# A change to a kernel

A Trainium2 kernel in Tile for eight cores. Each change is traced through the code before it is run; then its result is given, and at the end why.

## The inputs

From the reference program:

~~~python
kernel_name = 'mk_xattn_ffn_d1_seqx_r4_3cdfb0'
~~~

The reference program's inputs, by name, type and shape, before any split over the cores:

~~~text
x: bfloat16 [128, 128, 256]
ctx_1024: bfloat16 [128, 128, 256]
L0_xattn_Wq: bfloat16 [256, 256]
L0_xattn_bq: bfloat16 [256]
L0_xattn_Wk: bfloat16 [256, 256]
L0_xattn_bk: bfloat16 [256]
L0_xattn_Wv: bfloat16 [256, 256]
L0_xattn_bv: bfloat16 [256]
L0_xattn_Wo: bfloat16 [256, 256]
L0_xattn_bo: bfloat16 [256]
L0_ffn_W1: bfloat16 [256, 128]
L0_ffn_b1: bfloat16 [128]
L0_ffn_W2: bfloat16 [128, 8]
L0_ffn_b2: bfloat16 [8]
L0_ffn_expert_W: bfloat16 [8, 256, 256]
L0_ffn_expert_b: bfloat16 [8, 256]
~~~

## The kernel

This version passes the check below.

~~~python
import concourse.tile as tile
import concourse.bass as bass
from concourse import mybir
dt = mybir.dt
F32, F16, BF = dt.float32, dt.float16, dt.bfloat16
A = mybir.AluOpType
AF = mybir.ActivationFunctionType
PSUM = bass.MemoryType.PSUM
DRAM = bass.MemoryType.DRAM
AX = mybir.AxisListType
NG = 8
GS = 2
NT = GS * 128
EPS = 1e-5
def input_shard_spec():
    sh = (("core_a", "core_b", "hbm"), None, None)
    return {"x": sh, "ctx_1024": sh}
def kernel(tc, ins, outs):
    nc = tc.nc
    V, S, P, T = nc.vector, nc.scalar, nc.gpsimd, nc.tensor
    x, ctx, out = ins["x"], ins["ctx_1024"], outs[0]
    W = lambda k: ins[k][:]
    with (
        tc.tile_pool(name="const", bufs=1) as cp,
        tc.tile_pool(name="io", bufs=1) as io,
        tc.tile_pool(name="work", bufs=2) as wk,
        tc.tile_pool(name="ps", bufs=1, space=PSUM) as psp,
        tc.tile_pool(name="dram", bufs=2, space=DRAM) as dp,
    ):
        S.preload_act_table_set("natural_log_exp_and_others")
        BANKS = {"a": 2, "s": 4, "r": 1, "f": 1}
        def ps(shape=(128, 512), d=F32, name="ps", tag="a"):
            return psp.tile(list(shape), d, name=name, tag=tag, bufs=BANKS[tag])
        def xload(eng, src, g, name):
            t = io.tile([128, GS, 256], BF, name=f"{name}{g}")
            eng.dma_start(out=t[:], in_=src[GS * g:GS * g + GS].rearrange("n t d -> t n d"))
            return t
        def wload(eng, key, name):
            t = cp.tile([128, 2, W(key).shape[1]], BF, name=name)
            eng.dma_start(out=t[:], in_=W(key).rearrange("(k p) n -> p k n", p=128))
            return t
        xs, cs = [xload(nc.sync, x, 0, "x")], [xload(nc.scalar, ctx, 0, "c")]
        wk_ = wload(nc.sync, "L0_xattn_Wk", "wk")
        wq = wload(nc.scalar, "L0_xattn_Wq", "wq")
        cols = cp.tile([128, 2, 2], BF, name="cols")
        for i, k in enumerate(("L0_xattn_bq", "L0_xattn_bk")):
            nc.gpsimd.dma_start(out=cols[:, i, :], in_=W(k).rearrange("(h p) -> p h", p=128))
        rows = cp.tile([1, 2, 256], BF, name="rows")
        for i, k in enumerate(("L0_xattn_bv", "L0_xattn_bo")):
            nc.gpsimd.dma_start(out=rows[:, i, :], in_=W(k).rearrange("(o n) -> o n", o=1))
        wv = wload(nc.sync, "L0_xattn_Wv", "wv")
        wo = wload(nc.sync, "L0_xattn_Wo", "wo")
        for g in range(1, 3):
            xs.append(xload(nc.sync, x, g, "x"))
            cs.append(xload(nc.sync, ctx, g, "c"))
        w1 = wload(nc.sync, "L0_ffn_W1", "w1")
        w2 = cp.tile([128, 8], F32, name="w2")
        w2b = cp.tile([128, 8], BF, name="w2b")
        nc.sync.dma_start(out=w2b[:], in_=W("L0_ffn_W2")[:, :])
        b1b = cp.tile([128, 128], BF, name="b1b")
        nc.gpsimd.dma_start(out=b1b[:], in_=W("L0_ffn_b1").partition_broadcast(128))
        b2b = cp.tile([128, 8], BF, name="b2b")
        nc.gpsimd.dma_start(out=b2b[:], in_=W("L0_ffn_b2").partition_broadcast(128))
        eb = cp.tile([16, 256], BF, name="eb")
        V.memset(eb[:], 0.0)
        nc.gpsimd.dma_start(out=eb[0:8], in_=W("L0_ffn_expert_b")[:, :])
        we = cp.tile([128, 2, 8, 256], BF, name="we")
        for k in range(2):
            nc.sync.dma_start(out=we[:, k], in_=W("L0_ffn_expert_W")[:, 128 * k:128 * k + 128, :].rearrange("e p n -> p e n"))
        for g in range(3, NG):
            xs.append(xload(nc.sync, x, g, "x"))
            cs.append(xload(nc.sync, ctx, g, "c"))
        ones = cp.tile([128, 128], F16, name="ones")
        P.memset(ones[:], 1.0)
        idf = cp.tile([128, 128], F16, name="idf")
        P.affine_select(out=idf[:], in_=ones[:], pattern=[[1, 128]], compare_op=A.is_equal, fill=0.0, base=0, channel_multiplier=-1)
        idb = cp.tile([128, 128], BF, name="idb")
        V.tensor_copy(out=idb[:], in_=idf[:])
        rvb = cp.tile([128, 128], BF, name="rvb")
        P.affine_select(out=rvb[:], in_=ones[:], pattern=[[1, 128]], compare_op=A.is_equal, fill=0.0, base=-127, channel_multiplier=1)
        tri = cp.tile([128, 128], F16, name="tri")
        P.affine_select(out=tri[:], in_=ones[:], pattern=[[1, 128]], compare_op=A.is_ge, fill=0.0, base=0, channel_multiplier=-1)
        md0 = cp.tile([128, 64], F16, name="md0")
        P.affine_select(out=md0[0:64], in_=ones[0:64, 0:64], pattern=[[1, 64]], compare_op=A.is_ge, fill=0.0, base=0, channel_multiplier=-1)
        P.affine_select(out=md0[64:128], in_=ones[64:128, 0:64], pattern=[[1, 64]], compare_op=A.is_ge, fill=0.0, base=-63, channel_multiplier=1)
        meo = cp.tile([128, 2], F32, name="meo")
        pidx = cp.tile([128, 1], dt.int32, name="pidx")
        P.iota(pidx[:], pattern=[[0, 1]], base=0, channel_multiplier=1)
        V.tensor_scalar(out=pidx[:], in0=pidx[:], scalar1=16, scalar2=None, op0=A.bitwise_and)
        V.tensor_scalar(out=meo[:, 1:2], in0=pidx[:], scalar1=1.0 / 16, scalar2=None, op0=A.mult)
        V.tensor_scalar(out=meo[:, 0:1], in0=meo[:, 1:2], scalar1=-1.0, scalar2=1.0, op0=A.mult, op1=A.add)
        cen = cp.tile([128, 2, 128], BF, name="cen")
        V.tensor_scalar(out=cen[:, 0, :], in0=idf[:], scalar1=-1.0 / 256, scalar2=None, op0=A.add)
        V.memset(cen[:, 1, :], -1.0 / 256)
        inv256 = cp.tile([128, 2], F16, name="inv256")
        V.memset(inv256[:], 1.0 / 256)
        rev8 = cp.tile([128, 8], F32, name="rev8")
        P.iota(rev8[:], pattern=[[-1, 8]], base=8, channel_multiplier=0, allow_small_or_imprecise_dtypes=True)
        onr = cp.tile([1, NT], BF, name="onr")
        V.memset(onr[:], 1.0)
        epst = cp.tile([128, 1], F32, name="epst")
        V.memset(epst[:], EPS)
        V.tensor_copy(out=w2[:], in_=w2b[:])
        bias = cp.tile([128, 2, 2], F32, name="bias")
        V.tensor_copy(out=bias[:], in_=cols[:])
        bias1 = cp.tile([128, 2, 2], F32, name="bias1")
        V.tensor_scalar(out=bias1[:], in0=bias[:], scalar1=1.0, scalar2=None, op0=A.add)
        vps = []
        for i in range(3):
            vp = cp.tile([128, GS, 8, 64], F16, name=f"vp{i}")
            P.memset(vp[:], 0.0)
            vps.append(vp)
        w1h = cp.tile([128, 2, 128], F16, name="w1h")
        w1l = cp.tile([128, 2, 128], F16, name="w1l")
        wec = cp.tile([128, 2, 8, 256], F16, name="wec")
        def prep_w1():
            pw = ps(name="pw1", tag="f")
            for m in range(2):
                for k in range(2):
                    T.matmul(pw[:, 128 * m:128 * m + 128], lhsT=cen[:, 0 if k == m else 1, :], rhs=w1[:, k, :], start=(k == 0), stop=(k == 1), skip_group_check=True)
            pv = pw[:, 0:256].rearrange("p (k n) -> p k n", k=2)
            yield
            S.activation(w1h[:], pv, AF.Copy)
            V.tensor_tensor(out=w1l[:], in0=pv, in1=w1h[:], op=A.subtract)
        def prep_we():
            for m in range(2):
                for e in range(0, 8, 2):
                    pw = ps(name="pwe", tag="f")
                    for k in range(2):
                        T.matmul(pw[:], lhsT=cen[:, 0 if k == m else 1, :], rhs=we[:, k, e:e + 2, :], start=(k == 0), stop=(k == 1))
                    yield
                    S.activation(wec[:, m, e:e + 2, :], pw[:].rearrange("p (e n) -> p e n", e=2), AF.Copy)
        every = [io.tile([128, 8, GS * 256], BF, name=f"every{g}") for g in range(NG)]
        def store(g):
            ov = out.rearrange("(r g n) t d -> g n t r d", r=8, g=NG)
            ev = every[g][:].rearrange("t r (n d) -> t n r d", n=GS)
            for n in range(GS):
                nc.sync.dma_start(out=ov[g, n], in_=ev[:, n])
        state = [dict() for _ in range(NG)]
        def phase_a(g):
            d = state[g]
            xt, ct = xs[g], cs[g]
            st = wk.tile([128, GS, 6], F32, name="st")
            for n in range(GS):
                V.bn_stats(out=st[:, n, :], in_=xt[:, n, :])
            sm = wk.tile([128, 8, GS], F32, name="sm")
            V.tensor_tensor(out=sm[:, 0], in0=st[:, :, 1], in1=st[:, :, 4], op=A.add)
            V.tensor_tensor(out=sm[:, 1], in0=st[:, :, 1], in1=st[:, :, 4], op=A.subtract)
            V.tensor_tensor(out=sm[:, 2], in0=st[:, :, 2], in1=st[:, :, 5], op=A.add)
            V.tensor_scalar(out=sm[:, 0], in0=sm[:, 0], scalar1=0.5, scalar2=None, op0=A.mult)
            V.tensor_tensor(out=sm[:, 1], in0=sm[:, 1], in1=sm[:, 1], op=A.mult)
            V.scalar_tensor_tensor(out=sm[:, 3], in0=sm[:, 1], scalar=64.0, in1=sm[:, 2], op0=A.mult, op1=A.add)
            S.activation(sm[:, 4], sm[:, 3], AF.Ln, bias=epst[:], scale=1.0 / 256)
            S.activation(sm[:, 5], sm[:, 4], AF.Exp, scale=-0.5)
            xn = wk.tile([128, GS, 256], F16, name="xn")
            for n in range(GS):
                V.tensor_scalar(out=xn[:, n, :], in0=xt[:, n, :], scalar1=sm[:, 0, n:n + 1], scalar2=sm[:, 5, n:n + 1], op0=A.subtract, op1=A.mult)
            yield
            tpc = ps((128, 2, NT), BF, "tpc")
            for n in range(GS):
                for h in range(2):
                    T.transpose(tpc[:, h, 128 * n:128 * n + 128], ct[:, n, 128 * h:128 * h + 128], (rvb if n % 2 else idb)[:])
            cT = wk.tile([128, 2, NT], BF, name="cT")
            S.activation(cT[:], tpc[:], AF.Copy)
            tpx = ps((128, 2, NT), F16, "tpx")
            for n in range(GS):
                for h in range(2):
                    T.transpose(tpx[:, h, 128 * n:128 * n + 128], xn[:, n, 128 * h:128 * h + 128], idf[:])
            xnT = wk.tile([128, 2, NT], F16, name="xnT")
            V.tensor_copy(out=xnT[:], in_=tpx[:])
            qk = wk.tile([128, 4, NT], F16, name="qk")
            for b, src, w in ((1, cT, wk_), (0, xnT, wq)):
                pq = ps((128, 2, NT), F32, name="pq")
                ee = wk.tile([128, 2, NT], F16, name="ee")
                yield
                for h in range(2):
                    for k in range(2):
                        T.matmul(pq[:, h], lhsT=w[:, k, 128 * h:128 * h + 128], rhs=src[:, k, :], start=(k == 0), stop=(k == 1), skip_group_check=True)
                    S.activation(ee[:, h, :], pq[:, h], AF.Exp, bias=bias[:, b, h:h + 1])
                V.tensor_scalar(out=ee[:], in0=ee[:], scalar1=1.0, scalar2=None, op0=A.min)
                for h in range(2):
                    V.scalar_tensor_tensor(out=qk[:, 2 - 2 * b + h, :], in0=pq[:, h], scalar=bias1[:, b, h:h + 1], in1=ee[:, h, :], op0=A.add, op1=A.max)
            d.update(qk=qk)
            yield
            vp = vps[g % 3]
            pv = ps(name="pv")
            for n in range(GS):
                o = pv[:, 256 * n:256 * n + 256]
                for k in range(2):
                    T.matmul(o, lhsT=cT[:, k, 128 * n:128 * n + 128], rhs=wv[:, k, :], start=(k == 0), stop=False, skip_group_check=True)
                T.matmul(o, lhsT=onr[:, 0:128], rhs=rows[:, 0, :], start=False, stop=True, skip_group_check=True)
            pvv = pv[:].rearrange("p (n r e d) -> p n r e d", n=2, e=2, d=16)
            for e in range(2):
                S.activation(vp[:, :, :, 48 * e:48 * e + 16], pvv[:, :, :, e, :], AF.Copy)
            qp = qk[:, 2:4, :]
            qeo = wk.tile([128, 2, 2, NT], F16, name="qeo")
            for e in range(2):
                V.tensor_scalar(out=qeo[:, :, e, :], in0=qp, scalar1=meo[:, e:e + 1], scalar2=None, op0=A.mult)
            yield
            tpq = ps((128, GS, 256), F16, "tpq")
            for n in range(GS):
                for h in range(2):
                    T.transpose(tpq[:, n, 128 * h:128 * h + 128], qk[:, 2 + h, 128 * n:128 * n + 128], idf[:])
            qn = wk.tile([128, GS, 256], F16, name="qn")
            V.tensor_copy(out=qn[:], in_=tpq[:])
            yield
            rz = wk.tile([128, 2, NT], F32, name="rz")
            pz = ps((128, 2, NT), F32, name="pz")
            for h in range(2):
                for n in range(GS):
                    T.matmul(pz[:, h, 128 * n:128 * n + 128], lhsT=qn[:, n, 128 * h:128 * h + 128], rhs=tri[:], start=True, stop=True, skip_group_check=True)
            S.activation(rz[:], pz[:], AF.Ln)
            S.activation(rz[:], rz[:], AF.Exp, scale=-1.0)
            d.update(xt=xt, vp=vp, qk=qk, qeo=qeo, rz=rz)
        def phase_b(g):
            d = state[g]
            xt = d["xt"]
            vp = d["vp"]
            qk = d["qk"]
            qeo = d["qeo"]
            rz = d["rz"]
            sa = wk.tile([128, 4, 2, 2, 2, 64], F16, name="sa")
            sd = wk.tile([128, 4, 2, 2, 64], F16, name="sd")
            pa = [ps(name=f"pa{r}", tag="s") for r in range(4)]
            for n in range(GS):
                for h in range(2):
                    for r in range(4):
                        q0 = 32 * r
                        T.matmul(
                            pa[r][:, 256 * n + 128 * h:256 * n + 128 * h + 128],
                            lhsT=qk[q0:q0 + 32, h, 128 * n:128 * n + 128],
                            rhs=qeo[q0:q0 + 32, h, :, 128 * n + 64:128 * n + 128],
                            start=True, stop=True, tile_position=(q0, 0), skip_group_check=True)
            for r in range(4):
                S.activation(sa[:, r].rearrange("p m h e t -> p (m h e t)"), pa[r][:], AF.Copy)
            for rr in range(0, 4, 2):
                for m in range(2):
                    vv = sa[:, rr:rr + 2, m].rearrange("p r h e t -> p r (h e) t")
                    if m == 0:
                        P.affine_select(out=vv, in_=vv, pattern=[[0, 2], [0, 4], [1, 64]], compare_op=A.is_ge, fill=0.0, base=64, channel_multiplier=-1)
                    else:
                        P.affine_select(out=vv, in_=vv, pattern=[[0, 2], [0, 4], [1, 64]], compare_op=A.is_ge, fill=0.0, base=-63, channel_multiplier=1)
            yield
            pd = [ps(name=f"pd{r}", tag="s") for r in range(4)]
            for n in range(GS):
                bp = 64 * n
                for h in range(2):
                    for r in range(4):
                        q0 = 32 * r
                        T.matmul(
                            pd[r][bp:bp + 64, 128 * h:128 * h + 128],
                            lhsT=qk[q0:q0 + 32, h, 128 * n + bp:128 * n + bp + 64],
                            rhs=qeo[q0:q0 + 32, h, :, 128 * n:128 * n + 64],
                            start=True, stop=True, tile_position=(q0, bp), skip_group_check=True)
            for r in range(4):
                S.activation(sd[:, r].rearrange("p h e t -> p (h e t)"), pd[r][:, 0:256], AF.Copy)
            for n in range(GS):
                v = sd[64 * n:64 * n + 64].rearrange("p r h e t -> p (r h e) t")
                P.affine_select(out=v, in_=v, pattern=[[0, 16], [1, 64]], compare_op=A.is_ge, fill=0.0, base=-63 * n, channel_multiplier=2 * n - 1)
            yield
            oT = wk.tile([128, 2, GS, 128], F16, name="oT")
            av = [ps(name=f"av{i}", tag="s") for i in range(2)]
            for n in range(GS):
                for h in range(2):
                    for e in range(2):
                        for r in range(4):
                            T.matmul(
                                av[n][32 * r:32 * r + 32, 128 * h + 64:128 * h + 128],
                                lhsT=vp[:, n, 4 * h + r, 32 * e:32 * e + 32],
                                rhs=sa[:, r, n, h, e, :],
                                start=(e == 0), stop=(e == 1), tile_position=(0, 32 * r), skip_group_check=True)
            yield
            for h in range(2):
                for e in range(2):
                    for n in range(2):
                        bp = 64 * n
                        for r in range(4):
                            T.matmul(
                                av[n][32 * r:32 * r + 32, 128 * h:128 * h + 64],
                                lhsT=vp[bp:bp + 64, n, 4 * h + r, 32 * e:32 * e + 32],
                                rhs=sd[bp:bp + 64, r, h, e, :],
                                start=(e == 0), stop=(e == 1), tile_position=(bp, 32 * r), skip_group_check=True)
            for n in range(GS):
                zv = rz[:].rearrange("p h (n t) -> p h n t", t=128)[:, :, n, :]
                V.tensor_tensor(out=oT[:, :, n, :], in0=av[n][:, 0:256].rearrange("p (h t) -> p h t", h=2), in1=zv, op=A.mult)
            yield
            x1 = ps((128, 2, NT), F32, name="x1", tag="r")
            for h in range(2):
                for k in range(2):
                    T.matmul(x1[:, h], lhsT=wo[:, k, 128 * h:128 * h + 128], rhs=oT[:, k].rearrange("p n t -> p (n t)"), start=(k == 0), stop=False, skip_group_check=True)
                T.matmul(x1[:, h], lhsT=rows[:, 1, 128 * h:128 * h + 128], rhs=onr[:], start=False, stop=False, skip_group_check=True)
                for n in range(GS):
                    T.matmul(x1[:, h, 128 * n:128 * n + 128], lhsT=xt[:, n, 128 * h:128 * h + 128], rhs=idb[:], start=False, stop=(n == GS - 1), skip_group_check=True)
            x1h = wk.tile([128, 2, NT], F16, name="x1h", bufs=3)
            x1l = wk.tile([128, 2, NT], F16, name="x1l")
            sq = wk.tile([128, 2, NT], BF, name="sq")
            S.activation(x1h[:], x1[:], AF.Copy)
            S.activation(sq[:], x1[:], AF.Square)
            V.tensor_tensor(out=x1l[:], in0=x1[:], in1=x1h[:], op=A.subtract)
            d.update(x1h=x1h, x1l=x1l, sq=sq)
        def phase_r(g):
            d = state[g]
            x1h = d["x1h"]
            x1l = d["x1l"]
            sq = d["sq"]
            pst = ps(name="pst", tag="r")
            for n in range(GS):
                for j, src in enumerate((x1h, sq)):
                    for k in range(2):
                        T.matmul(pst[:, 2 * n + j:2 * n + j + 1], lhsT=src[:, k, 128 * n:128 * n + 128], rhs=inv256[:, 0:1], start=(k == 0), stop=(k == 1), skip_group_check=True)
            s2 = wk.tile([128, 6, GS], F32, name="s2")
            ms = wk.tile([128, GS, 2], F32, name="ms")
            V.tensor_copy(out=ms[:], in_=pst[:, 0:2 * GS].rearrange("p (n j) -> p n j", j=2))
            V.tensor_tensor(out=s2[:, 0], in0=ms[:, :, 0], in1=ms[:, :, 0], op=A.mult)
            V.tensor_tensor(out=s2[:, 1], in0=ms[:, :, 1], in1=s2[:, 0], op=A.subtract)
            V.tensor_scalar(out=s2[:, 1], in0=s2[:, 1], scalar1=0.0, scalar2=None, op0=A.max)
            S.activation(s2[:, 2], s2[:, 1], AF.Ln, bias=epst[:])
            S.activation(s2[:, 3], s2[:, 2], AF.Exp, scale=0.5)
            S.activation(s2[:, 4], s2[:, 2], AF.Exp, scale=-0.5)
            dg = wk.tile([128, GS, 128], F16, name="dg")
            for n in range(GS):
                V.tensor_scalar(out=dg[:, n, :], in0=idf[:], scalar1=s2[:, 3, n:n + 1], scalar2=None, op0=A.mult)
            yield
            pz1 = ps((128, NT), F32, name="pz1", tag="r")
            for i, (w, src) in enumerate(((w1h, x1h), (w1l, x1h), (w1h, x1l))):
                for k in range(2):
                    T.matmul(pz1[:], lhsT=w[:, k, :], rhs=src[:, k, :], start=(i == 0 and k == 0), stop=False, skip_group_check=True)
            T.matmul(pz1[:], lhsT=b1b[:], rhs=dg[:].rearrange("p n t -> p (n t)"), start=False, stop=True, skip_group_check=True)
            hh = wk.tile([128, NT], F32, name="hh")
            S.activation(hh[:], pz1[:], AF.Relu)
            yield
            plg = ps(name="plg", tag="r")
            for n in range(GS):
                T.matmul(plg[:, 8 * n:8 * n + 8], lhsT=hh[:, 128 * n:128 * n + 128], rhs=w2[:], start=True, stop=True, skip_group_check=True)
            lg = wk.tile([128, GS, 8], F32, name="lg")
            wt = wk.tile([128, GS, 8], F32, name="wt")
            mx = wk.tile([128, 2, GS], F32, name="mx")
            go = wk.tile([128, GS, 16], F16, name="go")
            b3 = lambda ap: ap.unsqueeze(2).to_broadcast([128, GS, 8])
            V.tensor_tensor(out=lg[:], in0=b2b[:].unsqueeze(1).to_broadcast([128, GS, 8]), in1=b3(s2[:, 3]), op=A.mult)
            V.tensor_tensor(out=lg[:], in0=plg[:, 0:8 * GS].rearrange("p (n e) -> p n e", e=8), in1=lg[:], op=A.add)
            V.tensor_reduce(out=mx[:, 0], in_=lg[:], axis=AX.X, op=A.max)
            V.tensor_tensor(out=wt[:], in0=lg[:], in1=b3(mx[:, 0]), op=A.is_ge)
            V.tensor_tensor(out=wt[:], in0=wt[:], in1=rev8[:].unsqueeze(1).to_broadcast([128, GS, 8]), op=A.mult)
            V.tensor_reduce(out=mx[:, 1], in_=wt[:], axis=AX.X, op=A.max)
            V.tensor_tensor(out=go[:, :, 0:8], in0=wt[:], in1=b3(mx[:, 1]), op=A.is_equal)
            V.tensor_tensor(out=go[:, :, 8:16], in0=go[:, :, 0:8], in1=b3(s2[:, 4]), op=A.mult)
            yield
            ptg = ps((128, NT), F16, "ptg", tag="r")
            for n in range(GS):
                T.transpose(ptg[0:16, 128 * n:128 * n + 128], go[:, n, :], idf[:])
            gt = wk.tile([16, NT], F16, name="gt")
            S.activation(gt[:], ptg[0:16, :], AF.Copy)
            gd = dp.tile([8, NT], F16, name="gd")
            nc.sync.dma_start(out=gd[:], in_=gt[8:16, :])
            gb = wk.tile([128, 8, NT], F16, name="gb")
            nc.sync.dma_start(out=gb[:], in_=gd[:].rearrange("e t -> (e t)").partition_broadcast(128))
            d.update(gt=gt, gb=gb)
        def phase_f(g):
            d = state[g]
            x1h = d["x1h"]
            gt = d["gt"]
            gb = d["gb"]
            pf = ps((128, GS, 256), F32, name="pf", tag="f")
            for n in range(GS):
                mm = T.matmul(pf[:, n], lhsT=gt[:, 128 * n:128 * n + 128], rhs=eb[:], start=(n == 0), stop=False, skip_group_check=True)
                for h in range(2):
                    T.matmul(pf[:, n, 128 * h:128 * h + 128], lhsT=x1h[:, h, 128 * n:128 * n + 128], rhs=idf[:], start=False, stop=False, skip_group_check=True)
            xes = []
            def mask(e):
                xe = wk.tile([128, 2, 2, NT], F16, name="xe", bufs=6)
                V.tensor_tensor(
                    out=xe[:], in0=x1h[:].unsqueeze(1).to_broadcast([128, 2, 2, NT]),
                    in1=gb[:, e:e + 2].unsqueeze(2).to_broadcast([128, 2, 2, NT]), op=A.mult)
                xes.append(xe)
            mask(0)
            for e in range(8):
                yield
                if e % 2 == 0 and e < 6:
                    mask(e + 2)
                for n in range(GS):
                    for k in range(2):
                        T.matmul(pf[:, n], lhsT=xes[e // 2][:, e % 2, k, 128 * n:128 * n + 128], rhs=wec[:, k, e, :], start=False, stop=(e == 7 and k == 1), skip_group_check=True)
            yield
            ob = wk.tile([128, GS * 256], BF, name="ob")
            S.activation(ob[:], pf[:].rearrange("p n d -> p (n d)"), AF.Copy)
            cc.remote_dma_broadcast_einops(every[g][:], ob[:], remote_sem=cc.sems[g], repeat="R p f -> S p R f")
            cc.wait_inc(cc.sems[g], 16, acquire=[every[g][:]])
            if g > 0:
                store(g - 1)
            if g == NG - 1:
                store(g)
        LAG = {"a": 0, "b": 1, "r": 2, "f": 3}
        ORDER = "r0 f0 f1 a1 b0 f2 r1 a2 f3 b1 r2 a3 f4 b2 f5 r3 a4 f6 b3 a5 f7 f8 b4 f9 a6 a0".split()
        phases = {"a": phase_a, "b": phase_b, "r": phase_r, "f": phase_f}
        def prep():
            yield from prep_w1()
            yield from prep_we()
        with (
            tc.collective(replica_groups=[list(range(8))], shared_outs=[e[:] for e in every], sems=NG) as cc,
            tc.manual_schedule(engines={mybir.EngineType.PE}),
        ):
            prepare = prep()
            run = {}
            run["a", 0] = phase_a(0)
            next(run["a", 0])
            for p in range(NG + 3):
                for piece in ORDER:
                    ph = piece[0]
                    g = p - LAG[ph] + (piece == "a0")
                    if ph == "f" and p in (1, 2):
                        next(prepare, None)
                    if 0 <= g < NG:
                        if (ph, g) not in run:
                            run[ph, g] = phases[ph](g)
                        next(run[ph, g], None)
            assert all(next(gen, None) is None for gen in run.values())
~~~

## The check

Each version is built for the chip and then run in the instruction-level simulator with its race detector on. The run must end, and the outputs must be finite and agree with the reference within bounds. A version can fail by a data race, a semaphore race, a deadlock, NaN or inf, wrong values, a read of memory that it has not written, or a refusal by the build. The simulator fills memory that was never written with NaN and refuses most reads of bytes that still belong to an earlier tile. Tile gives a tile its slot at its first write; tiles of one tag take their slots in the order in which the code first writes them, while other ready work may be reordered; a deadlock over slots is found when the kernel is built. The race detector takes semaphore waits and drains, with what follows from them, as order. Queue order serves between TensorE's matmuls and transposes, except in the row-tile case below; on another engine it does not order a compute instruction's write after an earlier compute instruction's read, whatever the distance. It also counts as data races, when nothing orders them, two engines on one PSUM bank and 32-partition quadrant, reads included; two matmuls from different row tiles of one tiling mode into one bank and quadrant; and two Pool instructions in which different Q7 cores both read or both write the same 16 partitions, the cores being counted from each operand's start partition. A wait on an engine's compute instruction covers its earlier compute instructions. Most reads of SBUF or PSUM bytes last written under another tensor's name are refused, padding included.

## Change 1, to the kernel above

~~~diff
--- before.py
+++ after.py
@@ -180,7 +180,6 @@
                 V.tensor_scalar(out=ee[:], in0=ee[:], scalar1=1.0, scalar2=None, op0=A.min)
                 for h in range(2):
                     V.scalar_tensor_tensor(out=qk[:, 2 - 2 * b + h, :], in0=pq[:, h], scalar=bias1[:, b, h:h + 1], in1=ee[:, h, :], op0=A.add, op1=A.max)
-            d.update(qk=qk)
             yield
             vp = vps[g % 3]
             pv = ps(name="pv")
@@ -197,6 +196,7 @@
             for e in range(2):
                 V.tensor_scalar(out=qeo[:, :, e, :], in0=qp, scalar1=meo[:, e:e + 1], scalar2=None, op0=A.mult)
             yield
+            d.update(xt=xt, vp=vp, qk=qk, qeo=qeo)
             tpq = ps((128, GS, 256), F16, "tpq")
             for n in range(GS):
                 for h in range(2):
@@ -211,14 +211,13 @@
                     T.matmul(pz[:, h, 128 * n:128 * n + 128], lhsT=qn[:, n, 128 * h:128 * h + 128], rhs=tri[:], start=True, stop=True, skip_group_check=True)
             S.activation(rz[:], pz[:], AF.Ln)
             S.activation(rz[:], rz[:], AF.Exp, scale=-1.0)
-            d.update(xt=xt, vp=vp, qk=qk, qeo=qeo, rz=rz)
+            d.update(rz=rz)
         def phase_b(g):
             d = state[g]
             xt = d["xt"]
             vp = d["vp"]
             qk = d["qk"]
             qeo = d["qeo"]
-            rz = d["rz"]
             sa = wk.tile([128, 4, 2, 2, 2, 64], F16, name="sa")
             sd = wk.tile([128, 4, 2, 2, 64], F16, name="sd")
             pa = [ps(name=f"pa{r}", tag="s") for r in range(4)]
@@ -281,7 +280,7 @@
                                 rhs=sd[bp:bp + 64, r, h, e, :],
                                 start=(e == 0), stop=(e == 1), tile_position=(bp, 32 * r), skip_group_check=True)
             for n in range(GS):
-                zv = rz[:].rearrange("p h (n t) -> p h n t", t=128)[:, :, n, :]
+                zv = d["rz"][:].rearrange("p h (n t) -> p h n t", t=128)[:, :, n, :]
                 V.tensor_tensor(out=oT[:, :, n, :], in0=av[n][:, 0:256].rearrange("p (h t) -> p h t", h=2), in1=zv, op=A.mult)
             yield
             x1 = ps((128, 2, NT), F32, name="x1", tag="r")
@@ -390,9 +389,13 @@
                 store(g - 1)
             if g == NG - 1:
                 store(g)
-        LAG = {"a": 0, "b": 1, "r": 2, "f": 3}
-        ORDER = "r0 f0 f1 a1 b0 f2 r1 a2 f3 b1 r2 a3 f4 b2 f5 r3 a4 f6 b3 a5 f7 f8 b4 f9 a6 a0".split()
-        phases = {"a": phase_a, "b": phase_b, "r": phase_r, "f": phase_f}
+        PERIOD = 13.0
+        DUE = (
+            (phase_a, (0.0, 3.0, 5.0, 6.5, 7.5, 9.5, 11.5)),
+            (phase_b, (10.5, 13.5, 16.5, 18.5, 20.5)),
+            (phase_r, (23.5, 27.0, 29.0, 31.5)),
+            (phase_f, (36.5, 37.0, 38.2, 39.4, 40.6, 41.8, 43.0, 44.2, 45.4, 46.6)),
+        )
         def prep():
             yield from prep_w1()
             yield from prep_we()
@@ -400,18 +403,15 @@
             tc.collective(replica_groups=[list(range(8))], shared_outs=[e[:] for e in every], sems=NG) as cc,
             tc.manual_schedule(engines={mybir.EngineType.PE}),
         ):
-            prepare = prep()
-            run = {}
-            run["a", 0] = phase_a(0)
-            next(run["a", 0])
-            for p in range(NG + 3):
-                for piece in ORDER:
-                    ph = piece[0]
-                    g = p - LAG[ph] + (piece == "a0")
-                    if ph == "f" and p in (1, 2):
-                        next(prepare, None)
-                    if 0 <= g < NG:
-                        if (ph, g) not in run:
-                            run[ph, g] = phases[ph](g)
-                        next(run[ph, g], None)
-            assert all(next(gen, None) is None for gen in run.values())
+            todo = [(12.0 + 2.4 * n, 0, 0, None) for n in range(10)]
+            for g in range(NG):
+                for ph, (_, due) in enumerate(DUE):
+                    todo += [(PERIOD * g + t, 1, g, ph) for t in due]
+            run = {(0, None): prep()}
+            for _, _, g, ph in sorted(todo, key=lambda e: e[:3]):
+                if (g, ph) not in run:
+                    run[g, ph] = DUE[ph][0](g)
+                next(run[g, ph], None)
+            for gen in run.values():
+                for _ in gen:
+                    raise AssertionError("a phase has more pieces than due times")
~~~

### Trace

1. Hunks in order.
 - Hunk 1 drops `d.update(qk=qk)` at the end of phase_a's fourth piece.
 - Hunk 2 adds `d.update(xt=xt, vp=vp, qk=qk, qeo=qeo)` at the head of the sixth piece.
 - Hunk 3 leaves only `d.update(rz=rz)` at the end of the seventh piece, and phase_b loses its early `rz = d["rz"]`.
 - Hunk 4 reads `d["rz"]` where oT is formed.
 - Hunk 5 replaces LAG and ORDER by PERIOD and DUE.
 - Hunk 6 replaces the nested loop by a sort over due times. It touches no shape, but it changes the code order of every piece, hence PSUM tags a/s/r/f, the work slots, vps, and the spot of each `cc.wait_inc`.

2. Piece counts come first, since `next(run[g, ph], None)` hides a surplus due time and the final loop raises on a missing one.
 - phase_a yields after xn, twice in the b loop, after qk, after qeo and after qn. That is 6 yields, 7 pieces, 7 due times.
 - phase_b yields after the sa selects, after the sd selects, after the first av matmuls and after oT: 5 pieces, 5 due times.
 - phase_r has 3 yields: 4 pieces, 4 times.
 - phase_f has 8 yields in the loop and one after it: 10 pieces, 10 times.
 - prep has 1 + 8 yields: 10 pieces, times 12.0 to 33.6.
 Every generator ends at its last due time. The key `(0, None)` already sits in run, so `DUE[None]` is never indexed, and `e[:3]` never compares None with an integer.

3. Does the dictionary hold each key when it is read? For g=0, phase_a runs at 0, 3, 5, 6.5, 7.5, 9.5, 11.5. The update of xt, vp, qk, qeo runs at 9.5, and qeo was written in the 7.5 piece. phase_b opens at 10.5 and reads those four keys. `d["rz"]` is evaluated in b's fourth piece, 18.5, after `d.update(rz=rz)` at 11.5. x1h, x1l and sq are set at 20.5 and phase_r opens at 23.5. gt and gb are set at 31.5 and phase_f opens at 36.5. All g shift by 13, so the relations hold for g=3 and g=7. No KeyError, and every read is traced after its writer.

4. w1h and w1l are written in the second prep piece, 14.4; the first reader outside prep is pz1 of g=0 at 27.0. The last wec activation is traced at 33.6. The first wec matmul belongs to phase_f's second piece, 37.0. No weight is read before its write.

5. PSUM tag f, one bank. pw1 is written at 12.0 and read at 14.4, where the first pwe follows that read. Each later prep piece evacuates the old pwe before writing the next, and 33.6 only evacuates. pf of g=0 opens at 36.5 and is read at 46.6; pf of g=1 opens at 49.5; for g=7 the span is 127.5 to 137.6. Could two pf lives overlap, leaving PE in its manual order waiting on a slot whose reader comes later? The life is 10.1 and the period 13, so no.

6. Tag r, one bank, is the one shared by two phases. x1 is allocated, written and read inside b's fifth piece (20.5). pst, pz1, plg and ptg each live inside one r piece (23.5, 27, 29, 31.5). A piece is atomic in code order, so any interleaving has one life at a time. Middle trip: ptg of g=2 at 57.5, x1 of g=3 at 59.5, pst of g=3 at 62.5, each disjoint. At a tie, such as 31.5 for r of g=0 and b of g=1 (13+18.5), the sort takes g=0 first; b's fourth piece uses tag s only.

7. Tag a, two banks. The order in one trip is tpc, tpx (3.0), pq for k (written at 5.0), pq for q (6.5), pv (7.5), tpq (9.5), pz (11.5). The first pq is named in the 3.0 piece but first written at 5.0, after tpc and tpx have their readers traced. The next phase_a starts at 13.0 with no PSUM and takes its banks at 16.0. Phase_a instances never interleave, so each third tile finds its predecessor's readers earlier in the code.

8. Tag s, four banks. pa 0..3 at 10.5 are copied in the same piece; pd 0..3 at 13.5 likewise; av 0,1 are first written at 16.5 and read at 18.5. Phase_b of g+1 opens at 23.5. No other phase uses the tag. Row tiles: pa[r] and pd[r] each hold one row tile q0 per bank, and a new owner of the bank follows an ACT read that itself follows the old matmuls. For av, 128-row matmuls at position (0, 32r) precede 64-row ones at (bp, 32r). av[0] sees only row tile 0 in 64-row mode and av[1] only 64, so no pair of one mode shares a bank and quadrant across row tiles. The change alters only what stands between the pieces.

9. Work slots, two per tag unless noted, first write to last read against first write + 26.
 - xn 0 to 3; cT 3 to 7.5; xnT 3 to 6.5; qk 5 to 13.5; qeo 7.5 to 13.5; qn 9.5 to 11.5; rz 11.5 to 18.5.
 - sa 10.5 to 16.5; sd 13.5 to 18.5; oT 18.5 to 20.5.
 - x1l 20.5 to 27; sq to 23.5; dg 23.5 to 27; s2 23.5 to 29; hh 27 to 29; go 29 to 31.5; gt 31.5 to 36.5; gb 31.5 to 41.8 against 57.5.
 - x1h, three slots, 20.5 to 41.8 against 59.5.
 - ee twice per trip, each read in its own piece.
 - xe, six slots, four per trip: written at 36.5, 37.0, 39.4, 41.8, last read 45.4; the next trip begins at 49.5.
 None requires a slot before its last reader is traced, so a slot cycle has no starting point.

10. vps is not a rotating tag: three fixed tiles. vp0 is rewritten by g=3 at 46.5, while b of g=0 last reads it at 18.5; vp1 and vp2 stand alike. Tile tracks that write after read. The never-written middle columns come from `P.memset(vp[:], 0.0)`.

11. Accumulation in pf: `start=(n == 0)` clears the bits of the whole bank once. The PSUM page of the Trainium skill says that such a clear covers the 2 KiB bank and that a later matmul without it overwrites where the bit is clear. Could another start land in that bank mid-group? Only prep and pf use tag f, and prep ended at 33.6, so the interleaved r, a and b starts fall in other banks.

12. Collective part. Each g sends into its own `every[g]` with `cc.sems[g]`, waits for 16, then stores g-1. The last pieces fall at 46.6+13g, increasing in g, the same on all eight cores; each core traces its send before its own wait. store(6) and store(7) come at 137.6, after both waits. The internals of cc are not printed; nothing in its calls changed.

13. Pool: the sa and sd selects keep their relative order. Reuse of either slot passes through ACT writes. SBUF size is unchanged.

14. Weighing: the riskiest new access is phase_b reading qk and qeo before rz exists, closed by the 9.5 update ahead of 10.5 and by the late `d["rz"]` at 18.5. The next is the single r bank, closed by lives that sit inside one piece. No fault is found; a pass is forecast, with remaining doubt in unseen builder behaviour.

Verdict before the run: it passes the check (chance of passing: 92 in 100).

### Result

The version passed the check.

## Why change 1 passed

A near version deadlocked:

~~~text
concourse.bass_interp.DeadlockException: Deadlock detected!
Tile xn_1579 (needed by I-1580, InstTensorScalarPtr from kernel.py::157) is waiting for a slot of tag 'xn' (without tag= or offset=, a tile's tag is its name) of pool 'work' (bufs=2); all of that tag's slots are held by xn_1250, xn_923.
Tile sm_2228 (needed by I-2229, InstTensorTensor from kernel.py::147) is waiting for a slot of tag 'sm' (without tag= or offset=, a tile's tag is its name) of pool 'work' (bufs=2); all of that tag's slots are held by sm_1570, sm_1899.
Tile pf_833 (needed by I-834, InstMatmult from kernel.py::365) is waiting for a slot of tag 'f' of pool 'ps' (bufs=1); all of that tag's slots are held by pwe_785.
[cut]
~~~

From that version to this one:

~~~diff
--- before.py
+++ after.py
@@ -404,5 +404,5 @@
             tc.manual_schedule(engines={mybir.EngineType.PE}),
         ):
-            todo = [(12.0 + 2.5 * n, 0, 0, None) for n in range(9)]
+            todo = [(12.0 + 2.4 * n, 0, 0, None) for n in range(10)]
             for g in range(NG):
                 for ph, (_, due) in enumerate(DUE):
~~~

The tightest place is tag `f`: `BANKS` gives it one bank, shared by `pw1`, every `pwe` and `pf`. `prep` has nine yields, so ten pieces, and the tenth only runs the last `S.activation(wec[:, m, e:e + 2, :], ...)`. `for n in range(10)` places it at 33.6, before `pf` of g=0 at 36.5 and the first `wec` matmul at 37.0.

The near version has `range(9)`. Its ninth call, at 32.0, writes the last `pwe` and stops at the yield. The copy-out is then traced only by the closing `for _ in gen`, after every phase. The message shows the result: `pf_833` waits for the tag `f` slot held by `pwe_785`.

The cycle, by the code: the slot needs the late activation. That activation overwrites the part of `wec` for m=1, e=6 and 7, which earlier-traced `phase_f` matmuls read, so it must follow them. Those matmuls write `pf`, which needs the slot. The waits of `xn_1579` and `sm_2228` are likely only the back-up behind it.

The deciding rule is in the check's text: a slot is taken at first write, in code order within a tag, and a deadlock over slots is found at build. The message names only the slots waited for and their holders. Elsewhere, due times keep each slot's last reader ahead of the tile that reuses the slot, as with `pf`, whose life of 10.1 is under the period of 13.

On a chip. No chip run of this version is shown, and a pass in the simulator leaves that open.

The trace in hindsight. Steps 2, 4 and 5 decided it: ten prep pieces against ten times, the last evacuation at 33.6, one `f` life at a time.

Step 2 is false where it says "the final loop raises on a missing one". With exactly one time missing, `for _ in gen` runs the last piece and the generator ends without yielding, so nothing is raised. Only two or more missing pieces raise. The near version is that silent case. The counts themselves recount correctly, so the slip did not touch the verdict.

Step 8 is false where it says that a new owner of a tag `s` bank follows an ACT read. That holds for banks last held by `pa` or `pd`, but `av` is read by `V.tensor_tensor`, a VectorE instruction, so the next `pa` in those banks follows a VectorE read. That read also follows the old matmuls, so the conclusion stands.

Step 14 ranks the `qk`/`qeo` reads and the `r` bank as riskiest and leaves out the prep tail, which the near run shows to be fragile. The pass settles the doubt about builder behaviour for this schedule. Step 12 leaves the internals of `cc` open, and the simulator result clears that use.

To carry over. When a schedule steps generators by a fixed list of times, count yields plus one against the entries, including a last piece that only evacuates a PSUM tile from a one-bank tag. Check whether the closing guard truly raises when exactly one entry is missing.
